# A change to a kernel

A Trainium2 kernel in raw Bass. Each change is traced through the code before it is run; then its result is given, and at the end why.

## The inputs

From the reference program:

~~~python
kernel_name = 'mk_prb_d1_jaxref_r8_4e994b'
_drawn_inputs = setup_inputs
def setup_inputs(seed: int=0):
    np.random.seed(seed)
    _w = jnp.asarray
    def _L0_attn_setup():
        import jax, jax.numpy as jnp
        import numpy as np
        DIM = 128
        HEADS = 16
        HEAD_DIM = DIM // HEADS
        def get_rope_matrix(seq_len: int, dim: int) -> jnp.ndarray:
            half = dim // 2
            inv_freq = 1.0 / 10000.0 ** (jnp.arange(half, dtype=jnp.float32) / half)
            sinusoid = jnp.arange(seq_len, dtype=jnp.float32)[:, None] * inv_freq[None, :]
            return jnp.concatenate([jnp.cos(sinusoid), jnp.sin(sinusoid)], axis=-1)
        key = jax.random.key(seed)
        ks = jax.random.split(key, 6)
        B, T, D = (2, 256, DIM)
        scale = 1.0 / np.sqrt(D)
        return {'x': jax.random.normal(ks[0], (B, T, D), dtype=jnp.float32), 'Wq': jax.random.normal(ks[1], (D, D), dtype=jnp.float32) * scale, 'Wk': jax.random.normal(ks[2], (D, D), dtype=jnp.float32) * scale, 'Wv': jax.random.normal(ks[3], (D, D), dtype=jnp.float32) * scale, 'Wo': jax.random.normal(ks[4], (D, D), dtype=jnp.float32) * scale, 'bo': jax.random.normal(ks[5], (D,), dtype=jnp.float32) * 0.01}
    _L0_attn_in = _L0_attn_setup()
    def _L0_ffn_setup():
        import jax, jax.numpy as jnp
        import numpy as np
        NUM_GEMMS = 8
        HIDDEN = 128
        INTER = 512
        key = jax.random.key(seed)
        k_x, k_w1, k_b1, k_w2, k_b2 = jax.random.split(key, 5)
        x = jax.random.normal(k_x, (8, 256, HIDDEN), dtype=jnp.float32)
        s1 = 1.0 / np.sqrt(HIDDEN)
        s2 = 1.0 / np.sqrt(INTER)
        W1 = jax.random.uniform(k_w1, (NUM_GEMMS, INTER, HIDDEN), jnp.float32, -s1, s1)
        b1 = jax.random.uniform(k_b1, (NUM_GEMMS, INTER), jnp.float32, -s1, s1)
        W2 = jax.random.uniform(k_w2, (NUM_GEMMS, HIDDEN, INTER), jnp.float32, -s2, s2)
        b2 = jax.random.uniform(k_b2, (NUM_GEMMS, HIDDEN), jnp.float32, -s2, s2)
        return {'x': x, 'W1': W1, 'b1': b1, 'W2': W2, 'b2': b2}
    _L0_ffn_in = _L0_ffn_setup()
    _d = {'L0_attn_x': _L0_attn_in['x'], 'L0_attn_Wq': _L0_attn_in['Wq'], 'L0_attn_Wk': _L0_attn_in['Wk'], 'L0_attn_Wv': _L0_attn_in['Wv'], 'L0_attn_Wo': _L0_attn_in['Wo'], 'L0_attn_bo': _L0_attn_in['bo'], 'L0_ffn_W1': _L0_ffn_in['W1'], 'L0_ffn_b1': _L0_ffn_in['b1'], 'L0_ffn_W2': _L0_ffn_in['W2'], 'L0_ffn_b2': _L0_ffn_in['b2']}
    _x0 = _d['L0_attn_x']
    _d['L0_attn_x'] = jax.random.normal(jax.random.fold_in(jax.random.key(seed), 1), (8, 512, 128), dtype=_x0.dtype)
    del _x0
    return _d
def setup_inputs(seed=0):
    import zlib
    import numpy as np
    out = dict(_drawn_inputs(seed))
    spreads = {}
    factors = {'L0_attn_bo': 64.0,
     'L0_ffn_W1': 5.414,
     'L0_ffn_b1': 8.0,
     'L0_ffn_W2': 5.129,
     'L0_ffn_b2': 64.0}
    for name, (base, spread) in spreads.items():
        noise = np.random.default_rng([zlib.crc32(name.encode()), seed]).standard_normal(out[name].shape)
        drawn = base * np.exp(spread * noise) if base else spread * noise
        out[name] = jnp.asarray(drawn.astype(out[name].dtype))
    for name, factor in factors.items():
        out[name] = (out[name] * factor).astype(out[name].dtype)
    return out
~~~

## The kernel

This version passes the check below.

~~~python
from contextlib import ExitStack
import numpy as np
import concourse.bass as bass
from concourse import mybir
F32 = mybir.dt.float32
BF16 = mybir.dt.bfloat16
ALU = mybir.AluOpType
ACT = mybir.ActivationFunctionType
AX_X = mybir.AxisListType.X
P = 128
B, T, D = 8, 512, 128
H, HD = 16, 8
C = T // P
GH = 4
NG = H // GH
FC = 512 // P
NP3 = 3
ROWS = NP3 * NP3 * HD
MAX_ROW = 96
EPS = 1e-5
ONES_PAIR = float(np.array([0x3F803F80], np.uint32).view(np.float32)[0])
TILES = H * C
BANK = [t % 3 for t in range(TILES - 1)] + [1]
REUSE = [next(d for d in range(1, 5) if BANK[t - d] == BANK[t]) for t in range(TILES)]
START = ["xnT", "q", "k", "v", "gram", "wo2", "b1T", "w2T", "w12", "ffn"]
PROLOGUE = ["max"]
MIDDLE = ["xnT", "max0", "q", "k", "max1", "v", "w2T", "w12", "ffn", "max2", "max3", "out"]
FIRST = [j for j in MIDDLE if j != "out"]
LAST = ["max0", "max1", "max2", "out"]
def turn(b, kind, job):
    if kind == "prologue":
        return PROLOGUE.index(job)
    if kind == "first":
        return len(PROLOGUE) + FIRST.index(job)
    jobs = {"middle": MIDDLE, "last": LAST}[kind]
    return b * len(MIDDLE) + (len(PROLOGUE) + len(FIRST) - len(MIDDLE) + jobs.index(job))
def build(nc, x, wq, wk, wv, wo, bo, w1, b1, w2, b2, rope16, headmask, identity, out):
    with ExitStack() as ctx:
        def sb(name, shape, dt):
            return ctx.enter_context(nc.sbuf_tensor(name, shape, dt))
        def sem(name):
            return ctx.enter_context(nc.semaphore(name))
        ident = sb("ident", [P, P], F32)
        ident_b = sb("ident_b", [P, P], BF16)
        ones = sb("ones", [P, P], F32)
        rope_sb = sb("rope_sb", [P, C, P], F32)
        mask_sb = sb("mask_sb", [P, P], F32)
        gram = sb("gram", [P, P], F32)
        wq_sb = sb("wq_sb", [P, D], F32)
        wk_sb = sb("wk_sb", [P, D], F32)
        wv_sb = sb("wv_sb", [P, D], F32)
        wo_sb = sb("wo_sb", [P, D], F32)
        wo2 = sb("wo2", [P, D], F32)
        w1_sb = sb("w1_sb", [P, FC, D], F32)
        w2_sb = sb("w2_sb", [P, FC * P], F32)
        w2T = sb("w2T", [P, FC, D], F32)
        w12 = sb("w12", [P, D], F32)
        b1_rows = sb("b1_rows", [B * FC, P], F32)
        b1T = sb("b1T", [P, B * FC], F32)
        b1_now = sb("b1_now", [P, FC], F32)
        b1w2 = sb("b1w2", [P, FC, D], F32)
        b2_all = sb("b2_all", [P, B * D], F32)
        bo_all = sb("bo_all", [P, D], F32)
        bias = sb("bias", [P, D], F32)
        x_all = sb("x_all", [P, B * C * D], F32)
        stats = sb("stats", [P, B * C, 6], F32)
        mv = sb("mv", [P, B * C, 2], F32)
        rstd = sb("rstd", [P, B * C], F32)
        half = sb("half", [P, B * C], F32)
        xn = sb("xn", [P, C, D], F32)
        xnT = sb("xnT", [P, T], F32)
        qk_f = sb("qk_f", [P, 2, T], F32)
        qk_r = sb("qk_r", [P, 2, T], F32)
        parts = sb("parts", [P, 2, NP3, T], BF16)
        q_stack = sb("q_stack", [P, NG, GH, T], BF16)
        k_stack = sb("k_stack", [P, NG, GH, T], BF16)
        v_stage = sb("v_stage", [P, C, H, HD], F32)
        v_ones = sb("v_ones", [P, C, H, 32], F32)
        negmax = sb("negmax", [P, 2, GH * C], F32)
        zero16 = sb("zero16", [P, GH * C], F32)
        max_r = sb("max_r", [P, GH * C], F32)
        max_parts = sb("max_parts", [P, 2, P // (GH * C), GH * C], BF16)
        max_rows = sb("max_rows", [NP3 * GH * C, P], BF16)
        probs = sb("probs", [P, 2, GH, C, T], F32)
        u_sb = sb("u_sb", [P, NG, T], F32)
        heads = sb("heads", [P, T], F32)
        den = sb("den", [P, T // HD], F32)
        rden = sb("rden", [P, T // HD], F32)
        rden_all = sb("rden_all", [P, T], F32)
        headsn = sb("headsn", [P, T], F32)
        y_base = sb("y_base", [P, B * C * D], F32)
        y = sb("y", [P, C, D], F32)
        q_dram = nc.dram_tensor("q_scratch", [H, HD, NP3, NP3, T], BF16).ap()
        k_dram = nc.dram_tensor("k_scratch", [H, HD, NP3, NP3, T], BF16).ap()
        u_dram = nc.dram_tensor("u_scratch", [H, HD + 1, T], F32).ap()
        r_dram = nc.dram_tensor("r_scratch", [H, T], F32).ap()
        ps_m = ctx.enter_context(nc.psum_tensor("ps_m", [P, 3, T], F32))
        ps_e = ctx.enter_context(nc.psum_tensor("ps_e", [P, 3, T], F32))
        ps_u = ctx.enter_context(nc.psum_tensor("ps_u", [P, T], F32))
        ps_side = ctx.enter_context(nc.psum_tensor("ps_side", [P, T], F32))
        x0_in, x_in, wqkv_in, ffn_in, const_in, bias_in = map(
            sem, ["x0_in", "x_in", "wqkv_in", "ffn_in", "const_in", "bias_in"])
        filled, cleared = sem("filled"), sem("cleared")
        ln_stat, ln_rstd, xn_ready = map(sem, ["ln_stat", "ln_rstd", "xn_ready"])
        ident_ready = sem("ident_ready")
        start_mm, start_act, start_dve = sem("start_mm"), sem("start_act"), sem("start_dve")
        side_mm, side_evac = sem("side_mm"), sem("side_evac")
        qk_split, scratch_w = sem("qk_split"), sem("scratch_w")
        k_split = sem("k_split")
        stack_in = [sem(f"stack_in{g}") for g in range(NG)]
        v_copied = sem("v_copied")
        b1_copied, b1w2_done = sem("b1_copied"), sem("b1w2_done")
        bias_done, base_done = sem("bias_done"), sem("base_done")
        m_ready, m_done, max_split = map(sem, ["m_ready", "m_done", "max_split"])
        max_in = [sem(f"max_in{g}") for g in range(NG)]
        e_ready, e_done, pv_done, u_done = map(sem, ["e_ready", "e_done", "pv_done", "u_done"])
        u_out = [sem(f"u_out{g}") for g in range(NG)]
        heads_in, den_in, rden_done, rden_out, rden_in, norm_done = map(
            sem, ["heads_in", "den_in", "rden_done", "rden_out", "rden_in", "norm_done"])
        y_out = sem("y_out")
        block = ctx.enter_context(nc.Block())
        def last_done(b, kind, job):
            if kind == "first":
                return start_mm, START.index(job) + 1
            return side_mm, b * len(MIDDLE) + (len(PROLOGUE) + len(FIRST) - 2 * len(MIDDLE) + MIDDLE.index(job) + 1)
        start_bank = {"xnT": ps_side[:, :], "q": ps_m[:, 0, :], "k": ps_m[:, 1, :], "v": ps_m[:, 2, :],
                      "gram": ps_e[:, 0, :], "wo2": ps_e[:, 1, :], "b1T": ps_e[:, 2, :], "w2T": ps_u[:, :],
                      "w12": ps_e[:, 0, :], "ffn": ps_e[:, 1, :]}
        def started(job):
            return START.index(job) + 1
        @block.tensor
        def _(pe):
            def side(index):
                if not (isinstance(index, int) and index == 0):
                    pe.wait_ge(side_evac, index)
            def transpose4(bank, done, src):
                for c in range(4):
                    last = nc.tensor.transpose(bank[:, c * P:(c + 1) * P], src(c), ident[:, :])
                last.then_inc(done, 1)
            def job_xnT(b, bank, done):
                pe.wait_ge(xn_ready, 4 * b + 4)
                transpose4(bank, done, lambda c: xn[:, c, :])
            def job_project(bank, done, w):
                nc.tensor.matmul(bank, w[:, :], xnT[:, :], start=True, stop=True).then_inc(done, 1)
            def job_tokens(bank, done, lhsT, w):
                for c in range(C):
                    last = nc.tensor.matmul(bank[:, c * D:(c + 1) * D], lhsT[:, c * P:(c + 1) * P], w[:, :],
                                            start=True, stop=True)
                last.then_inc(done, 1)
            def job_w2T(b, bank, done):
                pe.wait_ge(ffn_in, 32 * b + 32)
                transpose4(bank, done, lambda c: w2_sb[:, c * P:(c + 1) * P])
            def job_w12(b, bank, done):
                for c in range(FC):
                    nc.tensor.matmul(bank[:, 0:D], w1_sb[:, c, :], w2T[:, c, :], start=(c == 0), stop=(c == FC - 1))
                pe.wait_ge(b1w2_done, 3 * b + 3)
                nc.tensor.matmul(bank[:, D:2 * D], ones[:, :], b1w2[:, 0, :], start=True, stop=True).then_inc(done, 1)
            def job_max(G, parity, index):
                side(index)
                pe.wait_ge(max_split, 4 * G + 4)
                nc.tensor.transpose(ps_side[:, 0:P // 2].bitcast(BF16),
                                    max_parts[:, parity, :, :].rearrange("p a n -> p (a n)"), ident_b[:, :]
                                    ).then_inc(side_mm, 1)
            def free_bank(done, b, tile):
                count = TILES * b + (tile - REUSE[tile] + 1)
                if not (isinstance(count, int) and count < 1):
                    pe.wait_ge(done, count)
            def m_tile(b, g, i, c):
                tile = GH * C * g + C * i + c
                free_bank(m_done, b, tile)
                nc.tensor.matmul(ps_m[:, BANK[tile], :], q_stack[0:MAX_ROW, g, i, c * P:(c + 1) * P],
                                 k_stack[0:MAX_ROW, g, i, :], start=True, stop=True).then_inc(m_ready, 1)
            def e_tile(b, g, i, c):
                tile = GH * C * g + C * i + c
                free_bank(e_done, b, tile)
                nc.tensor.matmul(ps_e[:, BANK[tile], :], k_stack[:, g, i, c * P:(c + 1) * P], q_stack[:, g, i, :],
                                 start=True, stop=True).then_inc(e_ready, 1)
            def pv_chunk(G, g, c):
                if c == 0:
                    pe.wait_ge(e_done, 16 * G + 16)
                    if not (isinstance(G, int) and G == 0):
                        pe.wait_ge(u_done, G)
                for j in range(GH):
                    last = nc.tensor.matmul(ps_u[32 * j:32 * j + 32, :], v_ones[:, c, GH * g + j, :],
                                            probs[:, g % 2, j, c, :], start=(c == 0), stop=(c == C - 1))
                last.then_inc(pv_done, 1)
            def step(b, s, kind, jobs):
                G = 4 * b + s
                do_m = kind != "last" or s < 2
                do_pv = not (kind == "first" and s == 0)
                g_m = (s + 2) % NG
                b_m = b if s < 2 else b + 1
                for i in range(GH):
                    if i == 0:
                        pe.wait_ge(max_in[s], 16 * b + 16)
                        if do_m:
                            pe.wait_ge(stack_in[g_m], 32 * b_m + 32)
                    for c in range(2):
                        e_tile(b, s, i, c)
                        if do_m:
                            m_tile(b_m, g_m, i, c)
                    if (i, 0) in jobs:
                        jobs[i, 0]()
                    if do_pv:
                        if s == 1:
                            pe.wait_ge(v_copied, 4 * b + (i + 1))
                        pv_chunk(G - 1, (s - 1) % NG, i)
                    for c in range(2, 4):
                        e_tile(b, s, i, c)
                        if do_m:
                            m_tile(b_m, g_m, i, c)
                    if (i, 1) in jobs:
                        jobs[i, 1]()
            def batch(b, kind):
                def on_side(name, job, *args):
                    def run():
                        side(turn(b, kind, name))
                        job(*args)
                    return run
                bank, done = ps_side[:, :], side_mm
                prepare0 = {} if kind == "last" else {
                    (0, 1): on_side("xnT", job_xnT, b + 1, bank, done),
                    (1, 1): on_side("q", job_project, bank, done, wq_sb),
                    (2, 0): on_side("k", job_project, bank, done, wk_sb)}
                prepare1 = {} if kind == "last" else {
                    (1, 0): on_side("v", job_tokens, bank, done, xnT, wv_sb),
                    (1, 1): on_side("w2T", job_w2T, b + 1, bank, done),
                    (2, 1): on_side("w12", job_w12, b + 1, bank, done),
                    (3, 1): on_side("ffn", job_tokens, bank, done, xnT, w12)}
                step(b, 0, kind, prepare0 | {(1, 0): lambda: job_max(4 * b + 1, 1, turn(b, kind, "max0"))})
                step(b, 1, kind, prepare1 | {(0, 1): lambda: job_max(4 * b + 2, 0, turn(b, kind, "max1"))})
                step(b, 2, kind, {(0, 1): lambda: job_max(4 * b + 3, 1, turn(b, kind, "max2"))})
                jobs = {}
                if kind != "last":
                    jobs[0, 1] = lambda: job_max(4 * b + 4, 0, turn(b, kind, "max3"))
                if kind != "first":
                    def output():
                        pe.wait_ge(norm_done, b)
                        job_tokens(bank, done, headsn, wo2)
                    jobs[2, 0] = on_side("out", output)
                step(b, 3, kind, jobs)
            at, done = start_bank, start_mm
            pe.wait_ge(const_in, 16)
            job_xnT(0, at["xnT"], done)
            pe.wait_ge(wqkv_in, 48)
            pe.wait_ge(start_act, 1)
            job_project(at["q"], done, wq_sb)
            job_project(at["k"], done, wk_sb)
            job_tokens(at["v"], done, xnT, wv_sb)
            pe.wait_ge(const_in, 64)
            for c in range(C):
                last = nc.tensor.matmul(at["gram"][:, 0:P], rope_sb[:, c, :], rope_sb[:, c, :],
                                        start=(c == 0), stop=(c == C - 1))
            last.then_inc(done, 1)
            pe.wait_ge(start_dve, 2)
            nc.tensor.matmul(at["wo2"][:, 0:D], gram[:, :], wo_sb[:, :], start=True, stop=True).then_inc(done, 1)
            pe.wait_ge(bias_in, 48)
            nc.tensor.transpose(at["b1T"][:, 0:B * FC], b1_rows[:, :], ident[0:B * FC, 0:B * FC]).then_inc(done, 1)
            job_w2T(0, at["w2T"], done)
            pe.wait_ge(start_act, 3)
            for G in range(2):
                pe.wait_ge(stack_in[G], 32)
                for i in range(GH):
                    for c in range(C):
                        m_tile(0, G, i, c)
                    if G == 1 and i == 0:
                        pe.wait_ge(start_act, 6)
                        job_w12(0, at["w12"], done)
                    if G == 1 and i == 1:
                        job_max(0, 0, turn(0, "prologue", "max"))
                    if G == 1 and i == 2:
                        pe.wait_ge(start_dve, 3)
                        job_tokens(at["ffn"], done, xnT, w12)
            pe.wait_ge(start_dve, 4)
            batch(0, "first")
            with pe.Fori(1, B - 1) as b:
                batch(b, "middle")
            batch(B - 1, "last")
            for c in range(C):
                pv_chunk(4 * B - 1, NG - 1, c)
            side(turn(B - 1, "last", "out") + 1)
            pe.wait_ge(norm_done, B)
            job_tokens(ps_side[:, :], side_mm, headsn, wo2)
        @block.scalar
        def _(act):
            def evac(index, pairs):
                act.wait_ge(side_mm, index + 1)
                for dst, src in pairs:
                    last = nc.scalar.activation(dst, src, ACT.Copy)
                last.then_inc(side_evac, 1)
            def evac_qk(b, index, o):
                if True:
                    act.wait_ge(scratch_w, 96 * b)
                evac(index, [(qk_f[:, o, :], ps_side[:, :]), (parts[:, o, 0, :], ps_side[:, :])])
            def evac_v(b, index):
                evac(index, [(v_stage[:, :, :, :].rearrange("p c h d -> p (c h d)"), ps_side[:, :])])
            def copy_v(c):
                nc.scalar.activation(v_ones[:, c, :, 0:HD], v_stage[:, c, :, :], ACT.Copy).then_inc(v_copied, 1)
            def evac_max(b, s, index):
                if not (isinstance(b, int) and b == 0 and s == 0):
                    before = b if s > 0 else b - 1
                    act.wait_ge(max_in[(s - 1) % NG], 16 * before + 16)
                evac(index, [(max_rows[:, :], ps_side[0:NP3 * GH * C, 0:P // 2].bitcast(BF16))])
            def evac_u(b, G, g):
                act.wait_ge(pv_done, 4 * G + 4)
                if not (isinstance(b, int) and b == 0):
                    act.wait_ge(u_out[g], 64 * b)
                nc.scalar.activation(u_sb[:, g, :], ps_u[:, :], ACT.Copy).then_inc(u_done, 1)
            def step(b, s, kind, jobs):
                G = 4 * b + s
                for i in range(GH):
                    for c in range(C):
                        if c == 2:
                            if (i, 0) in jobs:
                                jobs[i, 0]()
                            if i == GH - 1 and not (kind == "first" and s == 0):
                                evac_u(b if s > 0 else b - 1, G - 1, (s - 1) % NG)
                        if c == 3 and s == 0 and kind != "first":
                            act.wait_ge(pv_done, 16 * b + (i - 3))
                            copy_v(i)
                        act.wait_ge(e_ready, 16 * G + (4 * i + c + 1))
                        nc.scalar.activation(probs[:, s % 2, i, c, :], ps_e[:, BANK[16 * s + 4 * i + c], :], ACT.Exp,
                                             scale=float(HD) ** -0.5).then_inc(e_done, 1)
                    if (i, 1) in jobs:
                        jobs[i, 1]()
            def batch(b, kind):
                t = lambda job: turn(b, kind, job)
                flat = xnT[:, :]
                step(b, 0, kind, {(1, 0): lambda: evac_max(b, 1, t("max0"))} | ({} if kind == "last" else {
                    (0, 1): lambda: evac(t("xnT"), [(flat, ps_side[:, :])]),
                    (1, 1): lambda: evac_qk(b + 1, t("q"), 0),
                    (2, 0): lambda: evac_qk(b + 1, t("k"), 1)}))
                step(b, 1, kind, {(0, 1): lambda: evac_max(b, 2, t("max1"))} | ({} if kind == "last" else {
                    (1, 0): lambda: evac_v(b + 1, t("v")),
                    (1, 1): lambda: evac(t("w2T"), [(w2T[:, :, :].rearrange("p c h -> p (c h)"), ps_side[:, :])]),
                    }))
                step(b, 2, kind, {(0, 1): lambda: evac_max(b, 3, t("max2"))})
                step(b, 3, kind, {} if kind == "last" else {(0, 1): lambda: evac_max(b + 1, 0, t("max3"))})
            def start_evac(job, pairs):
                act.wait_ge(start_mm, started(job))
                for dst, src in pairs:
                    last = nc.scalar.activation(dst, src, ACT.Copy)
                last.then_inc(start_act, 1)
            at = start_bank
            start_evac("xnT", [(xnT[:, :], at["xnT"])])
            start_evac("q", [(parts[:, 0, 0, :], at["q"]), (qk_f[:, 0, :], at["q"])])
            start_evac("v", [(v_stage[:, :, :, :].rearrange("p c h d -> p (c h d)"), at["v"])])
            act.wait_ge(filled, 1)
            act.wait_ge(start_act, 3)
            for c in range(C):
                copy_v(c)
            start_evac("wo2", [(wo2[:, :], at["wo2"][:, 0:D])])
            start_evac("b1T", [(b1T[:, :], at["b1T"][:, 0:B * FC])])
            start_evac("w2T", [(w2T[:, :, :].rearrange("p c h -> p (c h)"), at["w2T"])])
            evac_max(0, 0, turn(0, "prologue", "max"))
            batch(0, "first")
            with act.Fori(1, B - 1) as b:
                batch(b, "middle")
            batch(B - 1, "last")
            evac_u(B - 1, 4 * B - 1, NG - 1)
        @block.vector
        def _(dve):
            def stat(c0, c1):
                for c in range(c0, c1):
                    last = nc.vector.bn_stats(stats[:, c, :], x_all[:, c * D:(c + 1) * D])
                last.then_inc(ln_stat, 1)
            def aggregate(c0, c1, count):
                dve.wait_ge(ln_stat, count)
                for c in range(c0, c1):
                    last = nc.vector.bn_aggr(mv[:, c, :], stats[:, c, :])
                last.then_inc(ln_stat, 1)
            def normalise(b, kind):
                dve.wait_ge(*last_done(b, kind, "xnT"))
                for c in range(C):
                    nc.vector.tensor_scalar(xn[:, c, :], x_all[:, bass.ds(b * (C * D) + (C + c) * D, D)],
                                            mv[:, bass.ds(b * C + (C + c), 1), 0], rstd[:, bass.ds(b * C + (C + c), 1)],
                                            ALU.subtract, ALU.mult).then_inc(xn_ready, 1)
            def reduce_tile(b, g, i, c):
                tile = GH * C * g + C * i + c
                dve.wait_ge(m_ready, TILES * b + (tile + 1))
                nc.vector.tensor_reduce(negmax[:, g % 2, C * i + c:C * i + c + 1], ps_m[:, BANK[tile], :],
                                        AX_X, ALU.max, negate=True).then_inc(m_done, 1)
            def reciprocals(b):
                dve.wait_ge(den_in, 16 * b + 16)
                if not (isinstance(b, int) and b == 0):
                    dve.wait_ge(rden_out, 16 * b)
                nc.vector.reciprocal(rden[:, :], den[:, :]).then_inc(rden_done, 1)
            def finish(b, index):
                dve.wait_ge(side_mm, index + 1)
                if not (isinstance(b, int) and b == 0):
                    dve.wait_ge(y_out, 16 * b)
                nc.vector.tensor_tensor(y[:, :, :].rearrange("p c d -> p (c d)"), ps_side[:, :],
                                        y_base[:, bass.ds(b * (C * D), C * D)], ALU.add).then_inc(side_evac, 1)
            def evac_w12(b, bank, done):
                nc.vector.tensor_copy(w12[:, :], bank[:, 0:D])
                nc.vector.tensor_tensor(bias[:, :], bank[:, D:2 * D], b2_all[:, bass.ds(b * D, D)],
                                        ALU.add).then_inc(done, 1)
            def evac_ffn(b, bank, done, count):
                rows = y_base[:, bass.ds(b * (C * D), C * D)]
                nc.vector.tensor_tensor(rows, bank, x_all[:, bass.ds(b * (C * D), C * D)], ALU.add).then_inc(done, 1)
                dve.wait_ge(done, count)
                rows4 = rows.rearrange("p (c d) -> p c d", c=C)
                nc.vector.tensor_tensor(rows4, rows4, bias[:, :].rearrange("p (o d) -> p o d", o=1).to_broadcast([P, C, D]),
                                        ALU.add).then_inc(base_done, 1)
            def step(b, s, kind, jobs):
                do_m = kind != "last" or s < 2
                for i in range(GH):
                    for c in range(C):
                        if do_m:
                            reduce_tile(b if s < 2 else b + 1, (s + 2) % NG, i, c)
                        if c % 2 and (i, c // 2) in jobs:
                            jobs[i, c // 2]()
            def batch(b, kind):
                t = lambda job: turn(b, kind, job)
                def side_w12():
                    dve.wait_ge(side_mm, t("w12") + 1)
                    evac_w12(b + 1, ps_side[:, :], side_evac)
                def side_ffn():
                    dve.wait_ge(side_mm, t("ffn") + 1)
                    evac_ffn(b + 1, ps_side[:, :], side_evac, t("ffn") + 1)
                if kind != "last":
                    normalise(b, kind)
                step(b, 0, kind, {})
                step(b, 1, kind, ({} if kind == "first" else {(3, 0): lambda: reciprocals(b - 1)}) |
                     ({} if kind == "last" else {(2, 1): side_w12, (3, 1): side_ffn}))
                step(b, 2, kind, {})
                step(b, 3, kind, {} if kind == "first" else {(2, 0): lambda: finish(b - 1, t("out"))})
            nc.vector.memset(half[:, :], -0.5).then_inc(cleared, 1)
            nc.vector.memset(zero16[:, :], 0.0).then_inc(cleared, 1)
            nc.vector.memset(max_parts[:, :, :, :], 0.0).then_inc(cleared, 1)
            nc.vector.memset(ones[:, :], 1.0).then_inc(cleared, 1)
            dve.wait_ge(x0_in, 16)
            stat(0, C)
            aggregate(0, C, 1)
            dve.wait_ge(ln_rstd, 2)
            for c in range(C):
                nc.vector.tensor_scalar(xn[:, c, :], x_all[:, c * D:(c + 1) * D], mv[:, c:c + 1, 0], rstd[:, c:c + 1],
                                        ALU.subtract, ALU.mult).then_inc(xn_ready, 1)
            nc.vector.memset(q_stack[64:P, :, :, :].rearrange("p g i t -> p (g i t)").bitcast(F32), 0.0).then_inc(cleared, 1)
            at = start_bank
            dve.wait_ge(start_mm, started("k"))
            nc.vector.tensor_copy(parts[:, 1, 0, :], at["k"]).then_inc(k_split, 1)
            dve.wait_ge(k_split, 1)
            nc.vector.tensor_tensor(qk_r[:, 1, :], at["k"], parts[:, 1, 0, :], ALU.subtract).then_inc(k_split, 1)
            dve.wait_ge(k_split, 2)
            nc.vector.tensor_copy(parts[:, 1, 1, :], qk_r[:, 1, :]).then_inc(k_split, 1)
            dve.wait_ge(k_split, 3)
            nc.vector.tensor_tensor(parts[:, 1, 2, :], qk_r[:, 1, :], parts[:, 1, 1, :], ALU.subtract).then_inc(start_dve, 1)
            dve.wait_ge(start_mm, started("gram"))
            dve.wait_ge(const_in, 64)
            nc.vector.tensor_tensor(gram[:, :], at["gram"][:, 0:P], mask_sb[:, :], ALU.mult).then_inc(start_dve, 1)
            nc.vector.tensor_copy(ident_b[:, :], ident[:, :]).then_inc(ident_ready, 1)
            dve.wait_ge(x_in, 16)
            stat(C, B * C)
            aggregate(C, B * C, 3)
            dve.wait_ge(bias_in, 48)
            nc.vector.tensor_tensor(b2_all[:, :].rearrange("p (g d) -> p g d", g=B), b2_all[:, :].rearrange("p (g d) -> p g d", g=B),
                                    bo_all[:, :].rearrange("p (o d) -> p o d", o=1).to_broadcast([P, B, D]),
                                    ALU.add).then_inc(bias_done, 1)
            dve.wait_ge(bias_done, 1)
            for G in range(2):
                for i in range(GH):
                    for c in range(C):
                        reduce_tile(0, G, i, c)
                    if G == 1 and i == 1:
                        dve.wait_ge(start_mm, started("w12"))
                        evac_w12(0, at["w12"], start_dve)
                    if G == 1 and i == 3:
                        dve.wait_ge(start_mm, started("ffn"))
                        evac_ffn(0, at["ffn"], start_dve, 4)
            dve.wait_ge(ln_rstd, 4)
            batch(0, "first")
            with dve.Fori(1, B - 1) as b:
                batch(b, "middle")
            batch(B - 1, "last")
            reciprocals(B - 1)
            finish(B - 1, turn(B - 1, "last", "out") + 1)
        @block.gpsimd
        def _(pool):
            def split_qk(count, o):
                nc.gpsimd.tensor_tensor(parts[:, o, 1, :], qk_f[:, o, :], parts[:, o, 0, :],
                                        ALU.subtract).then_inc(qk_split, 1)
                nc.gpsimd.tensor_tensor(qk_r[:, o, :], qk_f[:, o, :], parts[:, o, 0, :],
                                        ALU.subtract).then_inc(qk_split, 1)
                pool.wait_ge(qk_split, count + 2)
                nc.gpsimd.tensor_tensor(parts[:, o, 2, :], qk_r[:, o, :], parts[:, o, 1, :],
                                        ALU.subtract).then_inc(qk_split, 1)
            def split_max(G, parity):
                pool.wait_ge(m_done, 16 * G + 16)
                nc.gpsimd.tensor_tensor(max_parts[:, parity, 0, :], negmax[:, parity, :], zero16[:, :],
                                        ALU.add).then_inc(max_split, 1)
                pool.wait_ge(max_split, 4 * G + 1)
                nc.gpsimd.tensor_tensor(max_parts[:, parity, 1, :], negmax[:, parity, :], max_parts[:, parity, 0, :],
                                        ALU.subtract).then_inc(max_split, 1)
                nc.gpsimd.tensor_tensor(max_r[:, :], negmax[:, parity, :], max_parts[:, parity, 0, :],
                                        ALU.subtract).then_inc(max_split, 1)
                pool.wait_ge(max_split, 4 * G + 3)
                nc.gpsimd.tensor_tensor(max_parts[:, parity, 2, :], max_r[:, :], max_parts[:, parity, 1, :],
                                        ALU.subtract).then_inc(max_split, 1)
            def multiply_b1(b):
                pool.wait_ge(b1_copied, b + 1)
                nc.gpsimd.tensor_tensor(b1w2[:, :, :], w2T[:, :, :],
                                        b1_now[:, :].rearrange("p (c o) -> p c o", o=1).to_broadcast([P, FC, D]),
                                        ALU.mult).then_inc(b1w2_done, 1)
                pool.wait_ge(b1w2_done, 3 * b + 1)
                nc.gpsimd.tensor_tensor(b1w2[:, 0:2, :], b1w2[:, 0:2, :], b1w2[:, 2:4, :], ALU.add).then_inc(b1w2_done, 1)
                pool.wait_ge(b1w2_done, 3 * b + 2)
                nc.gpsimd.tensor_tensor(b1w2[:, 0, :], b1w2[:, 0, :], b1w2[:, 1, :], ALU.add).then_inc(b1w2_done, 1)
            def copy_b1(b):
                nc.gpsimd.tensor_copy(b1_now[:, :], b1T[:, bass.ds(b * FC, FC)]).then_inc(b1_copied, 1)
            def norm(b):
                pool.wait_ge(heads_in, 16 * b + 16)
                pool.wait_ge(rden_in, 16 * b + 16)
                nc.gpsimd.tensor_tensor(headsn[:, :], heads[:, :], rden_all[:, :], ALU.mult).then_inc(norm_done, 1)
            def batch(b, kind):
                t = lambda job: turn(b, kind, job)
                split_max(4 * b + 1, 1)
                if kind != "last":
                    pool.wait_ge(side_evac, t("q") + 1)
                    split_qk(6 * b + 3, 0)
                    pool.wait_ge(side_evac, t("k") + 1)
                    split_qk(6 * b + 6, 1)
                    copy_b1(b + 1)
                split_max(4 * b + 2, 0)
                if kind != "last":
                    pool.wait_ge(side_evac, t("w2T") + 1)
                    multiply_b1(b + 1)
                split_max(4 * b + 3, 1)
                if kind != "last":
                    split_max(4 * b + 4, 0)
                if kind != "first":
                    norm(b - 1)
            def inverse_std(c0, c1, stat_count, rstd_count):
                pool.wait_ge(ln_stat, stat_count)
                nc.gpsimd.tensor_scalar(rstd[:, c0:c1], mv[:, c0:c1, 1], 1.0, EPS, ALU.mult, ALU.add).then_inc(ln_rstd, 1)
                pool.wait_ge(ln_rstd, rstd_count)
                nc.gpsimd.tensor_tensor(rstd[:, c0:c1], rstd[:, c0:c1], half[:, c0:c1], ALU.pow).then_inc(ln_rstd, 1)
            nc.gpsimd.memset(v_ones[:, :, :, :], 1.0).then_inc(filled, 1)
            pool.wait_ge(filled, 1)
            pool.wait_ge(cleared, 3)
            inverse_std(0, C, 2, 1)
            pool.wait_ge(ln_rstd, 2)
            nc.gpsimd.memset(k_stack[64:P, :, :, :].rearrange("p g i t -> p (g i t)").bitcast(F32),
                             ONES_PAIR).then_inc(filled, 1)
            pool.wait_ge(filled, 2)
            pool.wait_ge(start_act, 2)
            split_qk(0, 0)
            pool.wait_ge(start_act, 5)
            copy_b1(0)
            inverse_std(C, B * C, 4, 3)
            pool.wait_ge(start_act, 6)
            multiply_b1(0)
            split_max(0, 0)
            batch(0, "first")
            with pool.Fori(1, B - 1) as b:
                batch(b, "middle")
            batch(B - 1, "last")
            pool.wait_ge(side_mm, turn(B - 1, "last", "out") + 1)
            norm(B - 1)
        @block.sync
        def _(sp):
            def load_stack(g, b):
                hs = slice(GH * g, GH * g + GH)
                for stack, scratch in ((q_stack, q_dram), (k_stack, k_dram)):
                    sp.dma_start(stack[0:ROWS, g, :, :], scratch[hs].rearrange("h d a e t -> (d a e) h t")
                                 ).then_inc(stack_in[g], 16)
            def load_ffn(b):
                sp.dma_start(w1_sb[:, :, :], w1[b, :, :].rearrange("(c p) h -> p c h", p=P)).then_inc(ffn_in, 16)
                sp.dma_start(w2_sb[:, :], w2[b, :, :]).then_inc(ffn_in, 16)
            def store_q():
                for e in range(NP3):
                    sp.dma_start(q_dram[:, :, :, e, :].rearrange("h d a t -> (h d) a t"), parts[:, 0, :, :]).then_inc(scratch_w, 16)
            def store_k():
                for a in range(NP3):
                    sp.dma_start(k_dram[:, :, a, :, :].rearrange("h d e t -> (h d) e t"), parts[:, 1, :, :]).then_inc(scratch_w, 16)
            def store_max(index, g):
                sp.wait_ge(side_evac, index + 1)
                sp.dma_start(q_stack[MAX_ROW:MAX_ROW + NP3, g, :, :].rearrange("a i (c t) -> a (i c) t", c=C),
                             max_rows[:, :]).then_inc(max_in[g], 16)
            def store_u(b, g):
                sp.wait_ge(u_done, 4 * b + (g + 1))
                for j in range(GH):
                    sp.dma_start(u_dram[GH * g + j, :, :], u_sb[32 * j:32 * j + HD + 1, g, :]).then_inc(u_out[g], 16)
            def load_heads(b):
                for g in range(NG):
                    sp.wait_ge(u_out[g], 64 * b + 64)
                if not (isinstance(b, int) and b == 0):
                    sp.wait_ge(norm_done, b)
                sp.dma_start(den[:, :], u_dram[:, HD, :].rearrange("h (k t) -> h k t", k=HD)).then_inc(den_in, 16)
                sp.dma_start(heads[:, :], u_dram[:, 0:HD, :]).then_inc(heads_in, 16)
            def store_rden(b):
                sp.wait_ge(rden_done, b + 1)
                sp.dma_start(r_dram.rearrange("h (k t) -> (h k) t", k=HD), rden[:, :]).then_inc(rden_out, 16)
            def load_rden(b):
                sp.wait_ge(rden_out, 16 * b + 16)
                sp.dma_start(rden_all[:, :], r_dram.rearrange("h (o t) -> h o t", o=1).to_broadcast([H, HD, T])
                             ).then_inc(rden_in, 16)
            def store_y(b, index):
                sp.wait_ge(side_evac, index + 1)
                sp.dma_start(out[b, :, :].rearrange("(c p) d -> p c d", p=P), y[:, :, :]).then_inc(y_out, 16)
            def batch(b, kind):
                first, last = kind == "first", kind == "last"
                t = lambda job: turn(b, kind, job)
                if not first:
                    sp.wait_ge(e_ready, 64 * b)
                load_stack(3, b)
                if not last:
                    sp.wait_ge(*last_done(b, kind, "w12"))
                    load_ffn(b + 1)
                if not first:
                    store_u(b - 1, 2)
                store_max(t("max0"), 1)
                if not last:
                    sp.wait_ge(stack_in[3], 32 * b + 32)
                    sp.wait_ge(qk_split, 6 * b + 6)
                    store_q()
                    sp.wait_ge(qk_split, 6 * b + 9)
                    store_k()
                if not first:
                    store_u(b - 1, 3)
                store_max(t("max1"), 2)
                if not last:
                    sp.wait_ge(scratch_w, 96 * b + 192)
                    load_stack(0, b + 1)
                if not first:
                    load_heads(b - 1)
                if not last:
                    sp.wait_ge(e_ready, 64 * b + 32)
                    load_stack(1, b + 1)
                if not first:
                    sp.wait_ge(heads_in, 16 * b)
                    sp.wait_ge(den_in, 16 * b)
                store_u(b, 0)
                if not first:
                    store_rden(b - 1)
                store_max(t("max2"), 3)
                if not first:
                    load_rden(b - 1)
                if not last:
                    sp.wait_ge(e_ready, 64 * b + 48)
                    load_stack(2, b + 1)
                store_u(b, 1)
                if not last:
                    store_max(t("max3"), 0)
                if not first:
                    store_y(b - 1, turn(b, kind, "out"))
            x_rows = x.rearrange("b (c p) d -> p (b c) d", p=P)
            x_sb = x_all[:, :].rearrange("p (n d) -> p n d", d=D)
            sp.dma_start(x_sb[:, 0:C, :], x_rows[:, 0:C, :]).then_inc(x0_in, 16)
            sp.dma_start(ident[:, :], identity).then_inc(const_in, 16)
            for dst, src in ((wq_sb, wq), (wk_sb, wk), (wv_sb, wv)):
                sp.dma_start(dst[:, :], src).then_inc(wqkv_in, 16)
            sp.wait_ge(const_in, 16)
            sp.dma_start(rope_sb[:, :, :], rope16.rearrange("(c p) n -> p c n", p=P)).then_inc(const_in, 16)
            sp.dma_start(mask_sb[:, :], headmask).then_inc(const_in, 16)
            sp.dma_start(wo_sb[:, :], wo).then_inc(const_in, 16)
            load_ffn(0)
            sp.dma_start(b1_rows[:, :], b1.rearrange("g (c p) -> (g c) p", p=P)).then_inc(bias_in, 16)
            sp.dma_start(b2_all[:, :], b2.rearrange("(o g) h -> o (g h)", o=1).to_broadcast([P, B * D])).then_inc(bias_in, 16)
            sp.dma_start(bo_all[:, :], bo.rearrange("(o d) -> o d", o=1).to_broadcast([P, D])).then_inc(bias_in, 16)
            sp.dma_start(x_sb[:, C:B * C, :], x_rows[:, C:B * C, :]).then_inc(x_in, 16)
            sp.wait_ge(filled, 2)
            sp.wait_ge(cleared, 5)
            sp.wait_ge(start_dve, 1)
            store_k()
            sp.wait_ge(qk_split, 3)
            store_q()
            sp.wait_ge(scratch_w, 96)
            for g in range(3):
                load_stack(g, 0)
            store_max(turn(0, "prologue", "max"), 0)
            batch(0, "first")
            with sp.Fori(1, B - 1) as b:
                batch(b, "middle")
            batch(B - 1, "last")
            store_u(B - 1, 2)
            store_u(B - 1, 3)
            load_heads(B - 1)
            store_rden(B - 1)
            load_rden(B - 1)
            store_y(B - 1, turn(B - 1, "last", "out") + 1)
            sp.wait_ge(y_out, 16 * B)
def kernel(L0_attn_x, L0_attn_Wq, L0_attn_Wk, L0_attn_Wv, L0_attn_Wo, L0_attn_bo, L0_ffn_W1, L0_ffn_b1, L0_ffn_W2,
           L0_ffn_b2):
    import concourse.bacc as bacc
    from concourse.bass_utils import run_bass_kernel_spmd
    half = HD // 2
    inv_freq = (1.0 / 10000.0 ** (np.arange(half, dtype=np.float32) / half)).astype(np.float32)
    angle = np.arange(T, dtype=np.float32)[:, None] * inv_freq[None, :]
    rope = np.concatenate([np.cos(angle), np.sin(angle)], axis=-1).astype(np.float32)
    arrays = {
        "x": L0_attn_x, "wq": L0_attn_Wq, "wk": L0_attn_Wk, "wv": L0_attn_Wv, "wo": L0_attn_Wo, "bo": L0_attn_bo,
        "w1": L0_ffn_W1, "b1": L0_ffn_b1, "w2": L0_ffn_W2, "b2": L0_ffn_b2,
        "rope16": np.tile(rope, (1, H)),
        "headmask": np.kron(np.eye(H, dtype=np.float32), np.ones((HD, HD), np.float32)),
        "identity": np.eye(P, dtype=np.float32),
    }
    arrays = {f"in_{n}": np.ascontiguousarray(a) for n, a in arrays.items()}
    nc = bacc.Bacc("TRN2", target_bir_lowering=False, num_devices=1)
    args = [nc.dram_tensor(n, a.shape, mybir.dt.from_np(a.dtype), kind="ExternalInput").ap() for n, a in arrays.items()]
    args.append(nc.dram_tensor("out_y", (B, T, D), F32, kind="ExternalOutput").ap())
    build(nc, *args)
    r = run_bass_kernel_spmd(nc, [arrays], core_ids=[0])
    return r.results[0]["out_y"]
~~~

## The check

Each version is built for the chip and then run in the instruction-level simulator with its race detector on. The run must end, and the outputs must be finite and agree with the reference within bounds. A version can fail by a data race, a semaphore race, a deadlock, NaN or inf, wrong values, a read of memory that it has not written, or a refusal by the build. The simulator fills memory that was never written with NaN and refuses most reads of bytes that still belong to an earlier tile.

## Change 1, to the kernel above

~~~diff
--- before.py
+++ after.py
@@ -90,6 +90,8 @@
         headsn = sb("headsn", [P, T], F32)
         y_base = sb("y_base", [P, B * C * D], F32)
         y = sb("y", [P, C, D], F32)
+        heads_t = sb("heads_t", [P, C, P], F32)
+        rden_t = sb("rden_t", [P, 2, C, GH], F32)
         q_dram = nc.dram_tensor("q_scratch", [H, HD, NP3, NP3, T], BF16).ap()
         k_dram = nc.dram_tensor("k_scratch", [H, HD, NP3, NP3, T], BF16).ap()
         u_dram = nc.dram_tensor("u_scratch", [H, HD + 1, T], F32).ap()
@@ -118,6 +120,9 @@
         heads_in, den_in, rden_done, rden_out, rden_in, norm_done = map(
             sem, ["heads_in", "den_in", "rden_done", "rden_out", "rden_in", "norm_done"])
         y_out = sem("y_out")
+        last_mm, last_copied_a, last_copied_v, last_norm, last_y = map(
+            sem, ["last_mm", "last_copied_a", "last_copied_v", "last_norm", "last_y"])
+        last_pv_done = sem("last_pv_done")
         block = ctx.enter_context(nc.Block())
         def last_done(b, kind, job):
             if kind == "first":
@@ -184,6 +189,25 @@
                     last = nc.tensor.matmul(ps_u[32 * j:32 * j + 32, :], v_ones[:, c, GH * g + j, :],
                                             probs[:, g % 2, j, c, :], start=(c == 0), stop=(c == C - 1))
                 last.then_inc(pv_done, 1)
+            def last_pv(j):
+                for c in range(C):
+                    if j == GH - 1 or c == 0:
+                        pe.wait_ge(e_done, TILES * (B - 1) + 16 * (NG - 1) + C * j + (c + 1 if j == GH - 1 else C))
+                    last = nc.tensor.matmul(ps_m[32 * j:32 * j + 32, 2, :], v_ones[:, c, GH * (NG - 1) + j, :],
+                                            probs[:, (NG - 1) % 2, j, c, :], start=(c == 0), stop=(c == C - 1))
+                last.then_inc(last_pv_done, 1)
+            def untranspose(g):
+                if g == 0:
+                    pe.wait_ge(m_done, TILES * B)
+                if g >= 2:
+                    pe.wait_ge(last_norm, 2 * (g - 1))
+                pe.wait_ge(u_done, 4 * (B - 1) + g + 1)
+                for c in range(C):
+                    if g == NG - 1 and c == 2:
+                        pe.wait_ge(last_copied_v, 1)
+                    last = nc.tensor.transpose(ps_m[:, g % 2, c * P:(c + 1) * P], u_sb[:, g, c * P:(c + 1) * P],
+                                               ident[:, :])
+                last.then_inc(last_mm, 1)
             def step(b, s, kind, jobs):
                 G = 4 * b + s
                 do_m = kind != "last" or s < 2
@@ -229,8 +253,11 @@
                     (3, 1): on_side("ffn", job_tokens, bank, done, xnT, w12)}
                 step(b, 0, kind, prepare0 | {(1, 0): lambda: job_max(4 * b + 1, 1, turn(b, kind, "max0"))})
                 step(b, 1, kind, prepare1 | {(0, 1): lambda: job_max(4 * b + 2, 0, turn(b, kind, "max1"))})
-                step(b, 2, kind, {(0, 1): lambda: job_max(4 * b + 3, 1, turn(b, kind, "max2"))})
-                jobs = {}
+                step(b, 2, kind, {(0, 1): lambda: job_max(4 * b + 3, 1, turn(b, kind, "max2"))} | (
+                    {(2, 0): lambda: untranspose(0)} if kind == "last" else {}))
+                jobs = {} if kind != "last" else {
+                    (0, 1): lambda: untranspose(1), (1, 1): lambda: last_pv(0), (2, 1): lambda: last_pv(1),
+                    (3, 1): lambda: last_pv(2)}
                 if kind != "last":
                     jobs[0, 1] = lambda: job_max(4 * b + 4, 0, turn(b, kind, "max3"))
                 if kind != "first":
@@ -276,11 +303,21 @@
             with pe.Fori(1, B - 1) as b:
                 batch(b, "middle")
             batch(B - 1, "last")
+            last_pv(GH - 1)
+            untranspose(NG - 2)
+            untranspose(NG - 1)
+            pe.wait_ge(last_norm, 2 * NG)
             for c in range(C):
-                pv_chunk(4 * B - 1, NG - 1, c)
-            side(turn(B - 1, "last", "out") + 1)
-            pe.wait_ge(norm_done, B)
-            job_tokens(ps_side[:, :], side_mm, headsn, wo2)
+                last = nc.tensor.transpose(ps_m[:, 0, c * P:(c + 1) * P], heads_t[:, c, :], ident[:, :])
+                if c % 2:
+                    last.then_inc(last_mm, 1)
+            for c in range(C):
+                if c % 2 == 0:
+                    pe.wait_ge(last_copied_a if c == 0 else last_copied_v, 1 + c // 2)
+                last = nc.tensor.matmul(ps_side[:, c * D:(c + 1) * D], headsn[:, c * P:(c + 1) * P], wo2[:, :],
+                                        start=True, stop=True)
+                if c % 2:
+                    last.then_inc(last_mm, 1)
         @block.scalar
         def _(act):
             def evac(index, pairs):
@@ -357,7 +394,11 @@
             with act.Fori(1, B - 1) as b:
                 batch(b, "middle")
             batch(B - 1, "last")
-            evac_u(B - 1, 4 * B - 1, NG - 1)
+            act.wait_ge(last_pv_done, GH)
+            act.wait_ge(u_out[NG - 1], 64 * (B - 1))
+            nc.scalar.activation(u_sb[:, NG - 1, 0:T // 2], ps_m[:, 2, 0:T // 2], ACT.Copy).then_inc(u_done, 1)
+            act.wait_ge(last_mm, NG + 1)
+            nc.scalar.activation(headsn[:, 0:T // 2], ps_m[:, 0, 0:T // 2], ACT.Copy).then_inc(last_copied_a, 1)
         @block.vector
         def _(dve):
             def stat(c0, c1):
@@ -391,6 +432,16 @@
                     dve.wait_ge(y_out, 16 * b)
                 nc.vector.tensor_tensor(y[:, :, :].rearrange("p c d -> p (c d)"), ps_side[:, :],
                                         y_base[:, bass.ds(b * (C * D), C * D)], ALU.add).then_inc(side_evac, 1)
+            def normalise_group(g):
+                dve.wait_ge(last_mm, g + 1)
+                sums = ps_m[:, g % 2, :].rearrange("p (c j r) -> p c j r", c=C, j=GH)
+                nc.vector.reciprocal(rden_t[:, g % 2, :, :], sums[:, :, :, HD]).then_inc(last_norm, 1)
+                dve.wait_ge(last_norm, 2 * g + 1)
+                nc.vector.tensor_tensor(
+                    heads_t[:, :, :].rearrange("p c (g j d) -> p c g j d", g=NG, j=GH)[:, :, g, :, :],
+                    sums[:, :, :, 0:HD],
+                    rden_t[:, g % 2, :, :].rearrange("p c (j o) -> p c j o", o=1).to_broadcast([P, C, GH, HD]),
+                    ALU.mult).then_inc(last_norm, 1)
             def evac_w12(b, bank, done):
                 nc.vector.tensor_copy(w12[:, :], bank[:, 0:D])
                 nc.vector.tensor_tensor(bias[:, :], bank[:, D:2 * D], b2_all[:, bass.ds(b * D, D)],
@@ -424,6 +475,9 @@
                 step(b, 1, kind, ({} if kind == "first" else {(3, 0): lambda: reciprocals(b - 1)}) |
                      ({} if kind == "last" else {(2, 1): side_w12, (3, 1): side_ffn}))
                 step(b, 2, kind, {})
+                if kind == "last":
+                    normalise_group(0)
+                    normalise_group(1)
                 step(b, 3, kind, {} if kind == "first" else {(2, 0): lambda: finish(b - 1, t("out"))})
             nc.vector.memset(half[:, :], -0.5).then_inc(cleared, 1)
             nc.vector.memset(zero16[:, :], 0.0).then_inc(cleared, 1)
@@ -473,8 +527,21 @@
             with dve.Fori(1, B - 1) as b:
                 batch(b, "middle")
             batch(B - 1, "last")
-            reciprocals(B - 1)
-            finish(B - 1, turn(B - 1, "last", "out") + 1)
+            normalise_group(NG - 2)
+            dve.wait_ge(last_pv_done, GH)
+            dve.wait_ge(u_out[NG - 1], 64 * (B - 1))
+            nc.vector.tensor_copy(u_sb[:, NG - 1, T // 2:T], ps_m[:, 2, T // 2:T]).then_inc(last_copied_v, 1)
+            normalise_group(NG - 1)
+            dve.wait_ge(last_mm, NG + 2)
+            nc.vector.tensor_copy(headsn[:, T // 2:T], ps_m[:, 0, T // 2:T]).then_inc(last_copied_v, 1)
+            for n in range(2):
+                dve.wait_ge(last_mm, NG + 3 + n)
+                if n == 0:
+                    dve.wait_ge(y_out, 16 * (B - 1))
+                nc.vector.tensor_tensor(y[:, 2 * n:2 * n + 2, :].rearrange("p c d -> p (c d)"),
+                                        ps_side[:, n * 2 * D:(n + 1) * 2 * D],
+                                        y_base[:, ((B - 1) * C + 2 * n) * D:((B - 1) * C + 2 * n + 2) * D],
+                                        ALU.add).then_inc(last_y, 1)
         @block.gpsimd
         def _(pool):
             def split_qk(count, o):
@@ -555,8 +622,6 @@
             with pool.Fori(1, B - 1) as b:
                 batch(b, "middle")
             batch(B - 1, "last")
-            pool.wait_ge(side_mm, turn(B - 1, "last", "out") + 1)
-            norm(B - 1)
         @block.sync
         def _(sp):
             def load_stack(g, b):
@@ -630,7 +695,8 @@
                 if not first:
                     sp.wait_ge(heads_in, 16 * b)
                     sp.wait_ge(den_in, 16 * b)
-                store_u(b, 0)
+                if not last:
+                    store_u(b, 0)
                 if not first:
                     store_rden(b - 1)
                 store_max(t("max2"), 3)
@@ -639,8 +705,8 @@
                 if not last:
                     sp.wait_ge(e_ready, 64 * b + 48)
                     load_stack(2, b + 1)
-                store_u(b, 1)
                 if not last:
+                    store_u(b, 1)
                     store_max(t("max3"), 0)
                 if not first:
                     store_y(b - 1, turn(b, kind, "out"))
@@ -673,13 +739,11 @@
             with sp.Fori(1, B - 1) as b:
                 batch(b, "middle")
             batch(B - 1, "last")
-            store_u(B - 1, 2)
-            store_u(B - 1, 3)
-            load_heads(B - 1)
-            store_rden(B - 1)
-            load_rden(B - 1)
-            store_y(B - 1, turn(B - 1, "last", "out") + 1)
-            sp.wait_ge(y_out, 16 * B)
+            for n in range(2):
+                sp.wait_ge(last_y, n + 1)
+                sp.dma_start(out[B - 1, n * 2 * P:(n + 1) * 2 * P, :].rearrange("(c p) d -> p c d", p=P),
+                             y[:, 2 * n:2 * n + 2, :]).then_inc(y_out, 16)
+            sp.wait_ge(y_out, 16 * B + 16)
 def kernel(L0_attn_x, L0_attn_Wq, L0_attn_Wk, L0_attn_Wv, L0_attn_Wo, L0_attn_bo, L0_ffn_W1, L0_ffn_b1, L0_ffn_W2,
            L0_ffn_b2):
     import concourse.bacc as bacc
~~~

### Trace

1. The diff, in order:
- `heads_t` [P, C, P] F32 and `rden_t` [P, 2, C, GH] F32 are added in SBUF.
- Six semaphores are added: `last_mm`, `last_copied_a`, `last_copied_v`, `last_norm`, `last_y`, `last_pv_done`.
- PE gains `last_pv(j)` (into `ps_m` bank 2) and `untranspose(g)` (into `ps_m` bank g % 2), scheduled in steps 2 and 3 of the last batch.
- The PE tail becomes `last_pv(3)`, `untranspose(2)`, `untranspose(3)`, four transposes of `heads_t` into `ps_m` bank 0, and four matmuls into `ps_side`.
- The ACT tail copies the first half of `ps_m` bank 2 into `u_sb`, then the first half of bank 0 into `headsn`.
- DVE gains `normalise_group`. Its tail copies the second halves and forms `y` in two halves.
- Pool loses `norm(B - 1)`. SP loses the last batch's `store_u`, `load_heads`, `store_rden` and `load_rden`, and stores `y` in two halves.

2. Space. The new tiles take 2048 + 128 = 2176 bytes per partition. The old tiles sum to 200336 bytes (probs 65536, x_all, y_base, q_stack and k_stack 16384 each, the rest smaller). The new total is 202512, against about 212992 usable, so it fits with about 10 KiB spare. PSUM stays at 3 + 3 + 1 + 1 = 8 banks.

3. When may `untranspose(0)` overwrite `ps_m` bank 0? It waits `m_done >= TILES * B` = 512. The last batch runs m tiles only in steps 0 and 1, and DVE reduces all of them by the end of its step 1, so 512 is reached. It also waits `u_done >= 29`; `evac_u` of G = 28 runs at step 1, i = 3. All 128 partitions of `u_sb` hold data, since `v_ones` supplies 32 columns per head. Closed.

4. `untranspose(1)` in step 3 waits `u_done >= 30`, which comes from G = 29 at step 2. `untranspose(2)` waits `last_norm >= 2` and `u_done >= 31`. `untranspose(3)` waits `last_norm >= 4` and `u_done >= 32`, then `last_copied_v >= 1` before c = 2. The ACT copy raises `u_done` to 32 and the DVE copy raises `last_copied_v` to 1, both before `normalise_group(3)`, so no cycle forms. In mid-batch, `normalise_group(1)` precedes DVE's `finish`; it needs PE's job at step 3 (0, 1), which comes before `out` at (2, 0). No deadlock.

5. `last_pv(j)` waits `e_done` 448 + 48 + 4j + 4, that is 500, 504 and 508, then 509 to 512 tile by tile for j = 3. PE has issued those e tiles by jobs (1,1), (2,1), (3,1) and the tail. It writes partitions 32j to 32j+31 of bank 2, a separate quadrant per head, so each `start` clears only its own quadrant, as the Trainium skill's PSUM page describes zero regions. `v_ones` was waited for through `v_copied` in step 1. Values hold.

6. Layout: after the transpose the columns are 32j + r, and `sums` as (c j r) has r = 32, with r = 8 the sum and r < 8 the head. `heads_t` takes (g j d) = 16 × 8 columns, the row order of the old `headsn`. The multiply has one PSUM input and one SBUF input, so it is legal. `rden_t` is read after `last_norm >= 2g + 1`. Every column of `heads_t` is written by g = 0..3 before PE waits `last_norm >= 8`.

7. Counts. `last_mm`: 4 from untransposes, 5 and 6 from the transposes, 7 and 8 from the matmuls; the waits NG+1, NG+2 and NG+3+n match. `y_out`: 7 × 16 = 112 before the first write of `y`, then 144 = 16 × 8 + 16 at the end. `u_sb[:, 3]` is protected by `u_out[3] >= 448`. Each of `last_norm` and `last_copied_v` has one incrementing engine. No semaphore race shows.

8. Does dropping `side(turn(...) + 1)` expose `ps_side`? PE now waits `last_norm >= 8`, and the DVE instruction that raises it to 8 follows `finish` on the strict FIFO; the read precedes it. `headsn` for batch 6 was read by PE before the transposes that raise `last_mm` to 5, so the ACT overwrite follows it.

9. Is a PSUM bank touched by two engines at once? In bank 2, ACT runs `ps_m[:, 2, 0:T // 2]` after `last_pv_done >= 4`, and DVE runs `ps_m[:, 2, T // 2:T]` after the same count and the same `u_out` count. Nothing orders these two reads; the columns differ, but bank and all four quadrants coincide. The Trainium skill's PSUM page says that any two different engines on one bank × quadrant at once collide, ACT read with DVE read and disjoint columns included, and that guarding must be by bank.

10. The same question for bank 0. The transposes raise `last_mm` to 5 after c = 1, and PE goes straight on to c = 2 and c = 3 with no wait. ACT, on 5, reads columns 0 to 255 of that bank. A PE write and an ACT read of one bank are thus unordered. DVE's later read of columns 256 to 511 waits for 6, and is also unordered against ACT's read.

11. And for `ps_side`. After c = 1, `last_mm` is 7, and DVE reads columns 0 to 255. PE's c = 2 waits only `last_copied_v >= 2`, which DVE raised before its own wait for 7. So PE writes columns 256 to 511 while DVE reads the same bank. No line separates them.

12. Does the earlier code lean on such sharing? `job_tokens`, `transpose4` and `job_w12` raise their count once, after the last write to the bank, and one engine evacuates it. m and e tiles rotate through three banks. So whole-bank handover was the rule, and the tail departs from it in three places.

13. Weighing: values, counts, space and progress all hold. The fault met first is the paired ACT and DVE access to `ps_m` bank 2, followed by PE writing beside a reader in bank 0 and `ps_side`. The bytes are disjoint, so a check on bytes alone would let these through; a check by bank would not. The forecast is an unordered PSUM bank conflict in the tail.

Verdict before the run: it fails with a data race (chance of passing: 39 in 100).

### Result

The version failed with a data race.

~~~text
PsumBankConflict: PSUM bank conflict (core 0): DVE READ(ps_m) and the earlier Activation READ(ps_m) both use PSUM bank 2, partitions 0-31, and nothing orders them: the earlier instruction is Activation instruction #664 and engine DVE is only synchronized with Activation instructions through #663.
Prior Instruction I-2274 : ACT Activation wait:S[u_out3]>=448 out=[dt.float32@u_sb_set+1536:[[2048, 128], [1, 256]]] in=[dt.float32@ps_m_set+1024:[[1536, 128], [1, 256]], 0, 1, 0] func=ActivationFunctionType.Copy  update:S[u_done]++1
Current Instruction I-3067 : DVE TensorCopy wait:S[u_out3]>=448 out=[dt.float32@u_sb_set+1792:[[2048, 128], [1, 256]]] in=[dt.float32@ps_m_set+1280:[[1536, 128], [1, 256]]]  update:S[last_copied_v]++1
~~~

## Trying a fix

Step 9 found this: Activation #664 (I-2274) and DVE I-3067 read bank 2 unordered, partitions 0-31 included. The copies need disjoint quadrants. Steps 10 and 11 name the same slip in bank 0 and `ps_side`, whose halves need separate banks.

~~~diff
--- before.py
+++ after.py
@@ -204,5 +204,5 @@
                 pe.wait_ge(u_done, 4 * (B - 1) + g + 1)
                 for c in range(C):
-                    if g == NG - 1 and c == 2:
+                    if g == NG - 1 and c == 0:
                         pe.wait_ge(last_copied_v, 1)
                     last = nc.tensor.transpose(ps_m[:, g % 2, c * P:(c + 1) * P], u_sb[:, g, c * P:(c + 1) * P],
@@ -309,5 +309,5 @@
             pe.wait_ge(last_norm, 2 * NG)
             for c in range(C):
-                last = nc.tensor.transpose(ps_m[:, 0, c * P:(c + 1) * P], heads_t[:, c, :], ident[:, :])
+                last = nc.tensor.transpose(ps_m[:, c // 2, c * P:(c + 1) * P], heads_t[:, c, :], ident[:, :])
                 if c % 2:
                     last.then_inc(last_mm, 1)
@@ -315,5 +315,5 @@
                 if c % 2 == 0:
                     pe.wait_ge(last_copied_a if c == 0 else last_copied_v, 1 + c // 2)
-                last = nc.tensor.matmul(ps_side[:, c * D:(c + 1) * D], headsn[:, c * P:(c + 1) * P], wo2[:, :],
+                last = nc.tensor.matmul((ps_side, ps_u)[c // 2][:, c * D:(c + 1) * D], headsn[:, c * P:(c + 1) * P], wo2[:, :],
                                         start=True, stop=True)
                 if c % 2:
@@ -397,5 +397,5 @@
             act.wait_ge(last_pv_done, GH)
             act.wait_ge(u_out[NG - 1], 64 * (B - 1))
-            nc.scalar.activation(u_sb[:, NG - 1, 0:T // 2], ps_m[:, 2, 0:T // 2], ACT.Copy).then_inc(u_done, 1)
+            nc.scalar.activation(u_sb[0:P // 2, NG - 1, :], ps_m[0:P // 2, 2, :], ACT.Copy).then_inc(u_done, 1)
             act.wait_ge(last_mm, NG + 1)
             nc.scalar.activation(headsn[:, 0:T // 2], ps_m[:, 0, 0:T // 2], ACT.Copy).then_inc(last_copied_a, 1)
@@ -531,8 +531,8 @@
             dve.wait_ge(last_pv_done, GH)
             dve.wait_ge(u_out[NG - 1], 64 * (B - 1))
-            nc.vector.tensor_copy(u_sb[:, NG - 1, T // 2:T], ps_m[:, 2, T // 2:T]).then_inc(last_copied_v, 1)
+            nc.vector.tensor_copy(u_sb[P // 2:P, NG - 1, :], ps_m[P // 2:P, 2, :]).then_inc(last_copied_v, 1)
             normalise_group(NG - 1)
             dve.wait_ge(last_mm, NG + 2)
-            nc.vector.tensor_copy(headsn[:, T // 2:T], ps_m[:, 0, T // 2:T]).then_inc(last_copied_v, 1)
+            nc.vector.tensor_copy(headsn[:, T // 2:T], ps_m[:, 1, T // 2:T]).then_inc(last_copied_v, 1)
             for n in range(2):
                 dve.wait_ge(last_mm, NG + 3 + n)
@@ -540,5 +540,5 @@
                     dve.wait_ge(y_out, 16 * (B - 1))
                 nc.vector.tensor_tensor(y[:, 2 * n:2 * n + 2, :].rearrange("p c d -> p (c d)"),
-                                        ps_side[:, n * 2 * D:(n + 1) * 2 * D],
+                                        (ps_side, ps_u)[n][:, n * 2 * D:(n + 1) * 2 * D],
                                         y_base[:, ((B - 1) * C + 2 * n) * D:((B - 1) * C + 2 * n + 2) * D],
                                         ALU.add).then_inc(last_y, 1)
~~~

ACT takes quadrants 0 and 1, DVE quadrants 2 and 3, and `untranspose(3)` waits for both copies before its first read. Bank 1 is free after `last_norm >= 8`, and `ps_u` after `u_done >= 31`. No count or space total changes and no cycle appears. The remaining risks are a check that ignores quadrants, which the printed partitions 0-31 argue against, and a hidden fault in the tail. Chance of passing: 88 in 100.

The patched version passed the check.

The run confirms that the patched version passes the check; it was not run on a chip. The patch cures the fault: ACT now reads only partitions 0-63 of `ps_m` bank 2 and DVE only partitions 64-127, so they share no quadrant. Each copy now covers all columns of its partitions, so `untranspose(3)` waits for both copies before its first transpose, which gives up its overlap with the DVE copy. "need disjoint quadrants" and "need separate banks" are too strong, since waits between the accesses would also do. The bank 0 and `ps_side` hunks were not tested alone.

## Why change 1 failed

The deciding rule is the Trainium skill's PSUM page: two engines must not access one bank × quadrant at once, two reads included. Before the change `evac_u` had ACT alone empty `ps_u`, and `side_evac` handed `ps_side` over whole.

A chip would be harmed too if the reads overlap: that page measured ACT-read with DVE-read raising PSUM_COLLISION with wrong data, disjoint columns included. This kernel was not run on a chip.

The trace in hindsight. Steps 9, 10 and 11 find real conflicts. Step 9 decided it, though its closing words, that guarding must be by bank, are too strict: the page's rule is bank × quadrant, with the whole bank as its simple form, and the patch that passed splits bank 2 by quadrant. The failing run stopped at that pair, so the conflicts of steps 10 and 11 were never reported, but the code supports them: PE's third transpose has no wait after `last_mm` reaches 5, and its third matmul waits for `last_copied_v` 2, raised before DVE waits for 7. The patched version has neither, since `ps_m[:, c // 2, ...]` and `(ps_side, ps_u)[c // 2]` put each half in its own bank. The space total of 202512 bytes, `y_out` at 144 and the `last_mm` counts 5 to 8 recount correctly.

To carry over. When a change splits one PSUM bank's evacuation between ACT and DVE, or signals half a bank while PE keeps writing the rest, look for an order between the engines per bank and quadrant, not per column.
